# Last output step split into three PSUM pieces so that the final update and store overlap the matmuls

A Trainium2 kernel in raw Bass, reviewed for correctness before it was run.

## The reference

~~~python
import numpy as np
import jax
import jax.numpy as jnp
def _softmax(x, axis=-1):
    return jax.nn.softmax(x, axis=axis)
def _gelu(x):
    return jax.nn.gelu(x, approximate=True)
def _silu(x):
    return jax.nn.silu(x)
def _sigmoid(x):
    return jax.nn.sigmoid(x)
def _layernorm(x, axis=-1, eps=1e-05):
    m = jnp.mean(x, axis=axis, keepdims=True)
    v = jnp.var(x, axis=axis, keepdims=True)
    return (x - m) / jnp.sqrt(v + eps)
def _scatter_add(tgt, idx, src, axis=0):
    return tgt.at[idx].add(src)
def _segment_sum(src, seg, n):
    return jax.ops.segment_sum(src, seg, n)
kernel_name = 'mk_xattn_seq_d2_seqx_r8_6285d1'
def setup_inputs(seed: int=0):
    np.random.seed(seed)
    _w = jnp.asarray
    def _rec_inputs():
        import jax
        import jax.numpy as jnp
        _rk = jax.random.key(seed)
        x = 0.0002279 + 0.9999 * jax.random.normal(jax.random.fold_in(_rk, 1), (4, 256, 512), jnp.float32)
        _lenS = 256 - jax.random.randint(jax.random.fold_in(_rk, 7), (4,), 0, max(1, 256 // 4) + 1, jnp.int32)
        _lenS2 = 1601 - jax.random.randint(jax.random.fold_in(_rk, 8), (4,), 0, max(1, 1601 // 4) + 1, jnp.int32)
        _ctx_4096P = jax.random.normal(jax.random.fold_in(_rk, 11), (4, 16, 512), jnp.float32)
        _ctx_4096c = jax.random.dirichlet(jax.random.fold_in(_rk, 511), 0.3 * jnp.ones((16,), jnp.float32), (4, 1601))
        _ctx_4096t = jnp.einsum('bsk,bkd->bsd', _ctx_4096c, _ctx_4096P)
        _ctx_4096t = _ctx_4096t * jax.lax.rsqrt(jnp.mean(jnp.square(_ctx_4096t)) + 1e-12) * 0.953939
        ctx_4096 = -0.000702761 + 1.00443 * (_ctx_4096t + 0.3 * jax.random.normal(jax.random.fold_in(_rk, 611), (4, 1601, 512), jnp.float32))
        fside_BxSxS_0 = -0.000132966 + 0.0502041 * jax.random.normal(jax.random.fold_in(_rk, 12), (4, 256, 256), jnp.float32)
        return (x, ctx_4096, fside_BxSxS_0)
    x, ctx_4096, fside_BxSxS_0 = _rec_inputs()
    def _L0_xattn_setup():
        import jax, jax.numpy as jnp
        import numpy as np
        K = 8
        NUM_BLOCKS = 4
        SLOPE = 0.01
        def _lrelu(x):
            return jnp.where(x >= 0, x, SLOPE * x)
        def _knn_indices(xyz, k):
            sq = jnp.sum(xyz * xyz, axis=1)
            d2 = sq[:, :, None] + sq[:, None, :] - 2.0 * jnp.einsum('bdn,bdm->bnm', xyz, xyz)
            _, idx = jax.lax.top_k(-d2, k)
            return idx
        def _group_point(p, idx_t):
            return jnp.take_along_axis(p[:, :, None, :], idx_t, axis=3)
        key = jax.random.key(seed)
        k1, k2, k3, k4 = jax.random.split(key, 4)
        b, n, d = (4, 512, 64)
        xyz = jax.random.normal(k1, (b, 3, n), dtype=jnp.float32)
        points = jax.random.normal(k2, (b, d, n), dtype=jnp.float32)
        w_center = jax.random.normal(k3, (NUM_BLOCKS, d, d), dtype=jnp.float32) * 0.05
        w_neighbor = jax.random.normal(k4, (NUM_BLOCKS, d, d), dtype=jnp.float32) * 0.05
        return {'xyz': xyz, 'points': points, 'w_center': w_center, 'w_neighbor': w_neighbor}
    _L0_xattn_all = _L0_xattn_setup()
    _L0_xattn_in = {k: v for k, v in _L0_xattn_all.items() if k in ()}
    del _L0_xattn_all
    def _L1_xattn_setup():
        import jax, jax.numpy as jnp
        import numpy as np
        K = 8
        NUM_BLOCKS = 4
        SLOPE = 0.01
        def _lrelu(x):
            return jnp.where(x >= 0, x, SLOPE * x)
        def _knn_indices(xyz, k):
            sq = jnp.sum(xyz * xyz, axis=1)
            d2 = sq[:, :, None] + sq[:, None, :] - 2.0 * jnp.einsum('bdn,bdm->bnm', xyz, xyz)
            _, idx = jax.lax.top_k(-d2, k)
            return idx
        def _group_point(p, idx_t):
            return jnp.take_along_axis(p[:, :, None, :], idx_t, axis=3)
        key = jax.random.key(seed)
        k1, k2, k3, k4 = jax.random.split(key, 4)
        b, n, d = (4, 512, 64)
        xyz = jax.random.normal(k1, (b, 3, n), dtype=jnp.float32)
        points = jax.random.normal(k2, (b, d, n), dtype=jnp.float32)
        w_center = jax.random.normal(k3, (NUM_BLOCKS, d, d), dtype=jnp.float32) * 0.05
        w_neighbor = jax.random.normal(k4, (NUM_BLOCKS, d, d), dtype=jnp.float32) * 0.05
        return {'xyz': xyz, 'points': points, 'w_center': w_center, 'w_neighbor': w_neighbor}
    _L1_xattn_all = _L1_xattn_setup()
    _L1_xattn_in = {k: v for k, v in _L1_xattn_all.items() if k in ()}
    del _L1_xattn_all
    return {'x': x, 'ctx_4096': ctx_4096, 'fside_BxSxS_0': fside_BxSxS_0}
def reference(x, ctx_4096, fside_BxSxS_0):
    import jax
    import jax.numpy as jnp
    def _L0_xattn_ref(xyz, points, w_center, w_neighbor):
        import jax, jax.numpy as jnp
        import numpy as np
        K = 8
        NUM_BLOCKS = 4
        SLOPE = 0.01
        def _lrelu(x):
            return jnp.where(x >= 0, x, SLOPE * x)
        def _knn_indices(xyz, k):
            sq = jnp.sum(xyz * xyz, axis=1)
            d2 = sq[:, :, None] + sq[:, None, :] - 2.0 * jnp.einsum('bdn,bdm->bnm', xyz, xyz)
            _, idx = jax.lax.top_k(-d2, k)
            return idx
        def _group_point(p, idx_t):
            return jnp.take_along_axis(p[:, :, None, :], idx_t, axis=3)
        idx = _knn_indices(xyz, K)
        idx_t = jnp.transpose(idx, (0, 2, 1))[:, None, :, :]
        for i in range(NUM_BLOCKS):
            shortcut = points
            p = _lrelu(points)
            g = _group_point(p, idx_t)
            c = jnp.einsum('oi,bin->bon', w_center[i], p)
            gn = jnp.einsum('oi,bikn->bokn', w_neighbor[i], g)
            points = (c + gn.sum(axis=2)) / (K + 1.0) + shortcut
        return points
    def _L1_xattn_ref(xyz, points, w_center, w_neighbor):
        import jax, jax.numpy as jnp
        import numpy as np
        K = 8
        NUM_BLOCKS = 4
        SLOPE = 0.01
        def _lrelu(x):
            return jnp.where(x >= 0, x, SLOPE * x)
        def _knn_indices(xyz, k):
            sq = jnp.sum(xyz * xyz, axis=1)
            d2 = sq[:, :, None] + sq[:, None, :] - 2.0 * jnp.einsum('bdn,bdm->bnm', xyz, xyz)
            _, idx = jax.lax.top_k(-d2, k)
            return idx
        def _group_point(p, idx_t):
            return jnp.take_along_axis(p[:, :, None, :], idx_t, axis=3)
        idx = _knn_indices(xyz, K)
        idx_t = jnp.transpose(idx, (0, 2, 1))[:, None, :, :]
        for i in range(NUM_BLOCKS):
            shortcut = points
            p = _lrelu(points)
            g = _group_point(p, idx_t)
            c = jnp.einsum('oi,bin->bon', w_center[i], p)
            gn = jnp.einsum('oi,bikn->bokn', w_neighbor[i], g)
            points = (c + gn.sum(axis=2)) / (K + 1.0) + shortcut
        return points
    x = _L0_xattn_ref(ctx_4096, x, fside_BxSxS_0, fside_BxSxS_0)
    x = _L1_xattn_ref(ctx_4096, x, fside_BxSxS_0, fside_BxSxS_0)
    return x
_drawn_inputs = setup_inputs
def setup_inputs(seed=0):
    import zlib
    import numpy as np
    out = dict(_drawn_inputs(seed))
    spreads = {}
    factors = {}
    for name, (base, spread) in spreads.items():
        noise = np.random.default_rng([zlib.crc32(name.encode()), seed]).standard_normal(out[name].shape)
        drawn = base * np.exp(spread * noise) if base else spread * noise
        out[name] = jnp.asarray(drawn.astype(out[name].dtype))
    for name, factor in factors.items():
        out[name] = (out[name] * factor).astype(out[name].dtype)
    return out
~~~

## The kernel before

This version passed the check below.

~~~python
import concourse.bass as bass
from concourse import mybir
from contextlib import ExitStack
def knn_blocks_kernel(nc: bass.Bass, x: bass.AP, ctx_4096: bass.AP, fside: bass.AP, out: bass.AP):
    fp32 = mybir.dt.float32
    fp32r = mybir.dt.float32r
    bf16 = mybir.dt.bfloat16
    ALU = mybir.AluOpType
    ACT = mybir.ActivationFunctionType
    P = 128
    B, C, N = x.shape
    POINT_DIM = ctx_4096.shape[1]
    BLOCKS = fside.shape[0]
    LAYERS = 2 * BLOCKS
    K = 8
    SLOPE = 0.01
    CH = C // P
    NB = N // P
    KT = POINT_DIM // P
    HALF = P // 2
    LAST = KT * P + HALF
    TAKEN = -3.4028234663852886e38
    CHUNKS = [range(0, 4), range(4, 8), range(8, KT)]
    LOADS = [(0, 1, 0), (1, 1, 0), (2, 2, 0), (4, 4, 1), (8, 4, 2)]
    assert KT == 12 and LAST == POINT_DIM - 1 and NB == 4 and CH == 2 and K == 8
    es = ExitStack()
    with es:
        def sb(name, shape, dt):
            return es.enter_context(nc.sbuf_tensor(name, shape, dt))
        def sem(name):
            return es.enter_context(nc.semaphore(name))
        points = sb("points", [P, KT, N], fp32)
        rest = sb("rest", [P, N], fp32)
        hi_lo = sb("hi_lo", [P, N], fp32r)
        lo_hi = sb("lo_hi", [P, N], fp32r)
        last_row = sb("last_row", [P, B, N], fp32)
        last_col = sb("last_col", [P, B, NB], fp32)
        gram = sb("gram", [P, NB, N], fp32)
        dist = sb("dist", [P, NB, N], fp32)
        half_diag = sb("half_diag", [P, N], fp32)
        diag_hi = sb("diag_hi", [P, N], fp32r)
        diag_lo = sb("diag_lo", [P, N], fp32r)
        half_sq = sb("half_sq", [P, NB], fp32)
        top8 = sb("top8", [P, NB, K], fp32)
        marked = sb("marked", [P, NB, N], fp32)
        nbr = sb("nbr", [P, NB, N], bf16)
        adj = sb("adj", [P, B, NB, N], fp32r)
        ident = sb("ident", [P, P], fp32)
        ident_b = sb("ident_b", [P, P], bf16)
        ones = sb("ones", [P, P], fp32r)
        eye_wide = sb("eye_wide", [P, 2 * N - P], fp32)
        w_raw = sb("w_raw", [P, BLOCKS, CH, C], fp32)
        w_t = sb("w_t", [P, BLOCKS, CH, C], fp32)
        state = sb("state", [P, B, CH, N], fp32)
        relu = sb("relu", [P, B, CH, N], fp32)
        y_hi = sb("y_hi", [P, 2, NB, C], fp32r)
        y_lo = sb("y_lo", [P, 2, NB, C], fp32r)
        bank = [es.enter_context(nc.psum_tensor(f"bank{i}", [P, N], fp32)) for i in range(8)]
        SQ_BANK, LOW_BANKS, TR_BANKS = 4, (5, 4), (4, 5)
        Y_BANKS = ((0, 1), (2, 3))
        OUT_BANKS = ((6, 7), (4, 5))
        FIRST_OUT_BANKS = ((6, 7), (6, 7))
        points_in = [sem(f"points_in_{n}") for n in range(len(LOADS))]
        rest_in = sem("rest_in")
        last_in = sem("last_in")
        w_in = sem("w_in")
        x_in = [sem(f"x_in_{b}") for b in range(B)]
        stored = sem("stored")
        eye_zeroed = sem("eye_zeroed")
        consts_ready = sem("consts_ready")
        last_col_ready = sem("last_col_ready")
        rest_hi_ready = sem("rest_hi_ready")
        rest_ready = sem("rest_ready")
        w_turned = sem("w_turned")
        w_ready = sem("w_ready")
        chunk_used = sem("chunk_used")
        gram_done = sem("gram_done")
        gram_ready = sem("gram_ready")
        diag_ready = sem("diag_ready")
        diag_hi_ready = sem("diag_hi_ready")
        diag_split = sem("diag_split")
        sq_row_ready = sem("sq_row_ready")
        dist_ready = sem("dist_ready")
        low_turned = sem("low_turned")
        low_copied = sem("low_copied")
        marked_ready = sem("marked_ready")
        nbr_ready = sem("nbr_ready")
        nbr_turned = sem("nbr_turned")
        adj_ready = sem("adj_ready")
        relu_ready = sem("relu_ready")
        y_done = sem("y_done")
        y_hi_ready = sem("y_hi_ready")
        y_lo_ready = sem("y_lo_ready")
        out_done = sem("out_done")
        state_ready = sem("state_ready")
        block = es.enter_context(nc.Block())
        @block.sync
        def _(sp):
            def load_points(b, n):
                first, tiles, _ = LOADS[n]
                src = ctx_4096[b, 0:KT * P, :].rearrange("(p t) c -> p t c", t=KT)
                sp.dma_start(points[:, first:first + tiles, :], src[:, first:first + tiles, :])\
                  .then_inc(points_in[n], 16)
            def load_rest(b):
                for half in range(2):
                    sp.dma_start(rest[half * HALF:(half + 1) * HALF, :], ctx_4096[b, KT * P:LAST, :])\
                      .then_inc(rest_in, 16)
            for n in range(len(LOADS)):
                load_points(0, n)
            load_rest(0)
            sp.dma_start(w_raw[:, :, :, :], fside.rearrange("l (h p) i -> p l h i", p=P)).then_inc(w_in, 16)
            sp.dma_start(last_row[:, :, :], ctx_4096[:, LAST, :].partition_broadcast(P)).then_inc(last_in, 16)
            for b in range(B):
                sp.dma_start(state[:, b, :, :], x[b, :, :].rearrange("(h p) n -> p h n", p=P)).then_inc(x_in[b], 16)
            with sp.Fori(1, B) as b:
                for n, (_, _, chunk) in enumerate(LOADS):
                    if chunk < 2:
                        sp.wait_ge(chunk_used, b * 2 - 1 + chunk)
                    else:
                        sp.wait_ge(gram_done, b * NB)
                    load_points(b, n)
                load_rest(b)
            for b in range(B):
                for h in range(CH):
                    sp.wait_ge(state_ready, 2 * (B * (LAYERS - 1) + b) + h + 1)
                    sp.dma_start(out[b, h * P:(h + 1) * P, :], state[:, b, h, :]).then_inc(stored, 16)
            sp.wait_ge(stored, 16 * B * CH)
        @block.gpsimd
        def _(pool):
            pool.memset(ones[:, :].bitcast(fp32), 1.0).then_inc(consts_ready, 1)
            pool.memset(ident[:, :], 0.0).then_inc(eye_zeroed, 1)
            pool.memset(ident_b[:, :], 0.0).then_inc(eye_zeroed, 1)
            pool.memset(eye_wide[:, :], 0.0).then_inc(eye_zeroed, 1)
            pool.wait_ge(eye_zeroed, 3)
            for tile in (ident[:, :], ident_b[:, :], eye_wide[:, N - P:N]):
                pool.affine_select(out=tile, in_=tile, compare_op=ALU.not_equal, fill=1.0, base=0,
                                   pattern=[[-1, P]], channel_multiplier=1).then_inc(consts_ready, 1)
        @block.tensor
        def _(pe):
            def gram_rows(b, chunk, i, first_batch=False):
                for t in CHUNKS[chunk]:
                    if i == 0:
                        for n, (first, _, _) in enumerate(LOADS):
                            if first == t:
                                pe.wait_ge(points_in[n], 16 * (b + 1))
                    if t == 0 and not first_batch:
                        pe.wait_ge(gram_ready, b * NB - NB + i + 1)
                    mm = nc.tensor.matmul(bank[i][:, 0:N - i * P], points[:, t, i * P:(i + 1) * P],
                                          points[:, t, i * P:N], start=(t == 0), stop=False)
                if chunk == 2:
                    if i == 0:
                        pe.wait_ge(rest_ready, 2 * (b + 1))
                    for moving in (hi_lo, lo_hi):
                        mm = nc.tensor.matmul(bank[i][:, 0:N - i * P], hi_lo[:, i * P:(i + 1) * P],
                                              moving[:, i * P:N], start=False, stop=(moving is lo_hi))
                    mm.then_inc(gram_done, 1)
                elif i == NB - 1:
                    mm.then_inc(chunk_used, 1)
            def turn_weights(l):
                if l >= 2:
                    pe.wait_ge(w_ready, l - 1)
                for ih in range(CH):
                    for oh in range(CH):
                        mm = nc.tensor.transpose(bank[6 + l % 2][:, ih * C + oh * P:ih * C + (oh + 1) * P],
                                                 w_raw[:, l, oh, ih * P:(ih + 1) * P], ident[:, :])
                mm.then_inc(w_turned, 1)
            def square_row(b):
                pe.wait_ge(diag_split, b + 1)
                nc.tensor.matmul(bank[SQ_BANK][:, :], ones[:, :], diag_hi[:, :], start=True, stop=False)
                nc.tensor.matmul(bank[SQ_BANK][:, :], ones[:, :], diag_lo[:, :],
                                 start=False, stop=True).then_inc(sq_row_ready, 1)
            def turn_distances(b):
                pe.wait_ge(dist_ready, (b + 1) * NB)
                for i, at in ((1, 0), (2, P)):
                    for j in range(i):
                        mm = nc.tensor.transpose(bank[LOW_BANKS[0]][:, at + j * P:at + (j + 1) * P],
                                                 dist[:, j, i * P:(i + 1) * P], ident[:, :])
                mm.then_inc(low_turned, 1)
                for j in range(NB - 1):
                    mm = nc.tensor.transpose(bank[LOW_BANKS[1]][:, j * P:(j + 1) * P],
                                             dist[:, j, (NB - 1) * P:N], ident[:, :])
                mm.then_inc(low_turned, 1)
            def turn_neighbours(b):
                pe.wait_ge(nbr_ready, (b + 1) * NB)
                for g in range(2):
                    pair = bank[TR_BANKS[g]][:, :].bitcast(bf16)
                    for jj in range(2):
                        for i in range(NB):
                            mm = nc.tensor.transpose(pair[:, jj * N + i * P:jj * N + (i + 1) * P],
                                                     nbr[:, i, (2 * g + jj) * P:(2 * g + jj + 1) * P], ident_b[:, :])
                    mm.then_inc(nbr_turned, 1)
            def y_step(s, w, b):
                pe.wait_ge(relu_ready, s + 1)
                for q in range(NB):
                    dst = bank[Y_BANKS[b % 2][q // 2]][:, (q % 2) * C:(q % 2 + 1) * C]
                    for h in range(CH):
                        mm = nc.tensor.matmul(dst, relu[:, b, h, q * P:(q + 1) * P], w_t[:, w, h, :],
                                              start=(h == 0), stop=(h == CH - 1))
                    if q % 2:
                        mm.then_inc(y_done, 1)
            def out_step(s, b, banks):
                for h in range(CH):
                    for q in range(NB):
                        if h == 0 and q % 2 == 0:
                            pe.wait_ge(y_lo_ready, 2 * s + q // 2 + 1)
                        for part in (y_hi, y_lo):
                            mm = nc.tensor.matmul(bank[banks[h]][:, :], part[:, b % 2, q, h * P:(h + 1) * P],
                                                  adj[:, b, q, :], start=(q == 0 and part is y_hi),
                                                  stop=(q == NB - 1 and part is y_lo))
                    mm.then_inc(out_done, 1)
            for i in range(NB):
                gram_rows(0, 0, i, first_batch=True)
            for i in range(NB):
                gram_rows(0, 1, i, first_batch=True)
            pe.wait_ge(consts_ready, 4)
            pe.wait_ge(w_in, 16)
            turn_weights(0)
            turn_weights(1)
            gram_rows(0, 2, 0, first_batch=True)
            turn_weights(2)
            turn_weights(3)
            for i in range(1, NB):
                gram_rows(0, 2, i, first_batch=True)
            with pe.Fori(0, B - 1) as before:
                for i in range(2):
                    gram_rows(before + 1, 0, i)
                square_row(before)
                for i in range(2, NB):
                    gram_rows(before + 1, 0, i)
                gram_rows(before + 1, 1, 0)
                turn_distances(before)
                for i in range(1, NB):
                    gram_rows(before + 1, 1, i)
                gram_rows(before + 1, 2, 0)
                turn_neighbours(before)
                for i in range(1, NB):
                    gram_rows(before + 1, 2, i)
                pe.wait_ge(adj_ready, 2 * before + 2)
            pe.wait_ge(w_ready, BLOCKS)
            pe.wait_ge(gram_ready, (B - 1) * NB + 2)
            y_step(0, 0, 0)
            square_row(B - 1)
            pe.wait_ge(gram_ready, B * NB)
            y_step(1, 0, 1)
            turn_distances(B - 1)
            out_step(0, 0, FIRST_OUT_BANKS[0])
            y_step(2, 0, 2)
            pe.wait_ge(state_ready, 2)
            out_step(1, 1, FIRST_OUT_BANKS[1])
            y_step(3, 0, 3)
            pe.wait_ge(state_ready, 4)
            out_step(2, 2, FIRST_OUT_BANKS[0])
            turn_neighbours(B - 1)
            with pe.Fori(1, LAYERS) as l:
                for b in range(B):
                    y_step(l * B + b, l % BLOCKS, b)
                    if b == 0:
                        pe.wait_ge(adj_ready, 2 * B)
                    pe.wait_ge(state_ready, 2 * (l * B + b) - 2 * 2)
                    out_step(l * B + b - 1, (b - 1) % B, OUT_BANKS[(b - 1) % 2])
            pe.wait_ge(state_ready, 2 * (LAYERS * B - 2))
            out_step(LAYERS * B - 1, B - 1, OUT_BANKS[1])
        @block.scalar
        def _(act):
            def rest_high(b, first_batch=False):
                act.wait_ge(rest_in, 32 * (b + 1))
                if not first_batch:
                    act.wait_ge(gram_done, b * NB)
                for half, tile in enumerate((hi_lo, lo_hi)):
                    at = slice(half * HALF, (half + 1) * HALF)
                    nc.scalar.copy(tile[at, :], rest[at, :]).then_inc(rest_hi_ready, 1)
            def copy_low(b):
                act.wait_ge(low_turned, 2 * b + 1)
                nc.scalar.copy(dist[:, 1, 0:P], bank[LOW_BANKS[0]][:, 0:P]).then_inc(low_copied, 1)
                nc.scalar.copy(dist[:, 2, 0:2 * P], bank[LOW_BANKS[0]][:, P:3 * P]).then_inc(low_copied, 1)
                act.wait_ge(low_turned, 2 * b + 2)
                nc.scalar.copy(dist[:, 3, 0:3 * P], bank[LOW_BANKS[1]][:, 0:3 * P]).then_inc(low_copied, 1)
            def copy_adj(b):
                for g in range(2):
                    act.wait_ge(nbr_turned, 2 * b + g + 1)
                    nc.scalar.copy(adj[:, b, 2 * g:2 * g + 2, :],
                                   bank[TR_BANKS[g]][:, :].bitcast(bf16).rearrange("p (j n) -> p j n", j=2))\
                        .then_inc(adj_ready, 1)
            def y_high(s, b):
                for g in range(2):
                    act.wait_ge(y_done, 2 * s + g + 1)
                    nc.scalar.copy(y_hi[:, b % 2, 2 * g:2 * g + 2, :],
                                   bank[Y_BANKS[b % 2][g]][:, :].rearrange("p (q o) -> p q o", q=2))\
                        .then_inc(y_hi_ready, 1)
            rest_high(0, first_batch=True)
            for l in range(BLOCKS):
                act.wait_ge(w_turned, l + 1)
                nc.scalar.copy(w_t[:, l, :, :], bank[6 + l % 2][:, :].rearrange("p (h o) -> p h o", h=CH))\
                    .then_inc(w_ready, 1)
            with act.Fori(0, B - 1) as b:
                rest_high(b + 1)
                copy_low(b)
                copy_adj(b)
            y_high(0, 0)
            y_high(1, 1)
            copy_low(B - 1)
            y_high(2, 2)
            y_high(3, 3)
            copy_adj(B - 1)
            with act.Fori(1, LAYERS) as l:
                for b in range(B):
                    y_high(l * B + b, b)
        @block.vector
        def _(dve):
            def make_relu(b):
                nc.vector.scalar_tensor_tensor(relu[:, b, :, :], state[:, b, :, :], SLOPE, state[:, b, :, :],
                                               op0=ALU.mult, op1=ALU.max).then_inc(relu_ready, 1)
            def last_columns():
                for b in range(B):
                    for i in range(NB):
                        nc.vector.scalar_tensor_tensor(marked[:, b, i * P:(i + 1) * P], last_row[:, b, i * P:(i + 1) * P], 1.0, ident[:, :],
                                                       op0=ALU.mult, op1=ALU.mult,
                                                       accum_out=last_col[:, b, i:i + 1]).then_inc(last_col_ready, 1)
            def rest_low(b):
                for half, (high, low) in enumerate(((hi_lo, lo_hi), (lo_hi, hi_lo))):
                    at = slice(half * HALF, (half + 1) * HALF)
                    dve.wait_ge(rest_hi_ready, 2 * b + half + 1)
                    nc.vector.tensor_tensor(low[at, :], rest[at, :], high[at, :].bitcast(fp32), ALU.subtract)\
                        .then_inc(rest_ready, 1)
            def gram_and_diagonals(b):
                for i in range(NB):
                    dve.wait_ge(gram_done, b * NB + i + 1)
                    nc.vector.scalar_tensor_tensor(gram[:, i, i * P:N], last_row[:, b, i * P:N], last_col[:, b, i:i + 1],
                                                   bank[i][:, 0:N - i * P], op0=ALU.mult, op1=ALU.add)\
                        .then_inc(gram_ready, 1)
                    dve.wait_ge(gram_ready, b * NB + i + 1)
                    nc.vector.scalar_tensor_tensor(half_diag[:, i * P:(i + 1) * P], gram[:, i, i * P:(i + 1) * P], -0.5,
                                                   ident[:, :], op0=ALU.mult, op1=ALU.mult,
                                                   accum_out=half_sq[:, i:i + 1]).then_inc(diag_ready, 1)
                dve.wait_ge(diag_ready, b * NB + NB)
                nc.vector.tensor_copy(diag_hi[:, :], half_diag[:, :]).then_inc(diag_hi_ready, 1)
                dve.wait_ge(diag_hi_ready, b + 1)
                nc.vector.tensor_tensor(diag_lo[:, :], half_diag[:, :], diag_hi[:, :].bitcast(fp32), ALU.subtract)\
                    .then_inc(diag_split, 1)
            def distances(b):
                dve.wait_ge(sq_row_ready, b + 1)
                for i in range(NB):
                    nc.vector.scalar_tensor_tensor(dist[:, i, i * P:N], bank[SQ_BANK][:, i * P:N], half_sq[:, i:i + 1],
                                                   gram[:, i, i * P:N], op0=ALU.add, op1=ALU.add)\
                        .then_inc(dist_ready, 1)
                dve.drain()
            def neighbours(b, i):
                nc.vector.max(top8[:, i, :], dist[:, i, :])
                dve.drain()
                nc.vector.match_replace(marked[:, i, :], top8[:, i, :], dist[:, i, :], TAKEN).then_inc(marked_ready, 1)
                if i < NB - 1:
                    dve.wait_ge(low_copied, b * (NB - 1) + i + 1)
                dve.wait_ge(marked_ready, b * NB + i + 1)
                nc.vector.scalar_tensor_tensor(nbr[:, i, :], marked[:, i, :], TAKEN,
                                               eye_wide[:, N - (i + 1) * P:2 * N - (i + 1) * P],
                                               op0=ALU.is_equal, op1=ALU.add).then_inc(nbr_ready, 1)
            def y_low(s, b):
                for g in range(2):
                    dve.wait_ge(y_hi_ready, 2 * s + g + 1)
                    nc.vector.tensor_tensor(y_lo[:, b % 2, 2 * g:2 * g + 2, :],
                                            bank[Y_BANKS[b % 2][g]][:, :].rearrange("p (q o) -> p q o", q=2),
                                            y_hi[:, b % 2, 2 * g:2 * g + 2, :].bitcast(fp32),
                                            ALU.subtract).then_inc(y_lo_ready, 1)
            def update(s, b, banks):
                for h in range(CH):
                    dve.wait_ge(out_done, 2 * s + h + 1)
                    nc.vector.scalar_tensor_tensor(state[:, b, h, :], bank[banks[h]][:, :], 1.0 / (K + 1),
                                                   state[:, b, h, :], op0=ALU.mult, op1=ALU.add)\
                        .then_inc(state_ready, 1)
            def update_and_relu(s, b, banks):
                update(s, b, banks)
                dve.wait_ge(state_ready, 2 * s + 2)
                make_relu(b)
            rest_low(0)
            dve.wait_ge(consts_ready, 4)
            dve.wait_ge(last_in, 16)
            last_columns()
            for b in range(B):
                dve.wait_ge(x_in[b], 16)
                make_relu(b)
            dve.wait_ge(last_col_ready, B * NB)
            with dve.Fori(0, B - 1) as b:
                gram_and_diagonals(b)
                rest_low(b + 1)
                distances(b)
                for i in range(NB):
                    neighbours(b, i)
            gram_and_diagonals(B - 1)
            y_low(0, 0)
            distances(B - 1)
            y_low(1, 1)
            neighbours(B - 1, 0)
            neighbours(B - 1, 1)
            update_and_relu(0, 0, FIRST_OUT_BANKS[0])
            y_low(2, 2)
            neighbours(B - 1, 2)
            update_and_relu(1, 1, FIRST_OUT_BANKS[1])
            y_low(3, 3)
            neighbours(B - 1, 3)
            update_and_relu(2, 2, FIRST_OUT_BANKS[0])
            with dve.Fori(1, LAYERS) as l:
                for b in range(B):
                    y_low(l * B + b, b)
                    update_and_relu(l * B + b - 1, (b - 1) % B, OUT_BANKS[(b - 1) % 2])
            update(LAYERS * B - 1, B - 1, OUT_BANKS[1])
_INS = ['x', 'ctx_4096', 'fside_BxSxS_0']
_OUTS = [((4, 256, 512), 'float32')]
def kernel(**inputs):
    import numpy as _np
    import concourse.bacc as _bacc
    from concourse import mybir as _mybir
    from concourse.bass_utils import run_bass_kernel_spmd as _run
    nc = _bacc.Bacc("TRN2", target_bir_lowering=False, num_devices=1)
    arrays, args = {}, []
    for name in _INS:
        a = _np.ascontiguousarray(inputs[name])
        arrays[f"in_{name}_dram"] = a
        args.append(nc.dram_tensor(f"in_{name}_dram", a.shape, _mybir.dt.from_np(a.dtype), kind="ExternalInput").ap())
    for i, (shape, dtype) in enumerate(_OUTS):
        dt = _mybir.dt.from_np(_np.dtype(dtype))
        args.append(nc.dram_tensor(f"out_{i}_dram", shape, dt, kind="ExternalOutput").ap())
    knn_blocks_kernel(nc, *args)
    r = _run(nc, [arrays], core_ids=[0])
    return r.results[0]["out_0_dram"]
~~~

## The change

The tail of the kernel is a serial chain for the last batch of the last layer: matmuls into PSUM, a vector update, then a store. The change describes each output step as a list of pieces `(h, cols, bank)` and gives the final step three of them, splitting its second half by columns. Each half then has its own PSUM bank, so the vector engine can update and the sync queue can store one part while the tensor engine still computes the next. All other steps keep their two full-width pieces and their banks.

~~~diff
--- before.py
+++ after.py
@@ -57,10 +57,14 @@
         y_lo = sb("y_lo", [P, 2, NB, C], fp32r)
         bank = [es.enter_context(nc.psum_tensor(f"bank{i}", [P, N], fp32)) for i in range(8)]
         SQ_BANK, LOW_BANKS, TR_BANKS = 4, (5, 4), (4, 5)
         Y_BANKS = ((0, 1), (2, 3))
-        OUT_BANKS = ((6, 7), (4, 5))
-        FIRST_OUT_BANKS = ((6, 7), (6, 7))
+        ALL = slice(0, N)
+        EVEN_OUT = ((0, ALL, 6), (1, ALL, 7))
+        ODD_OUT = ((0, ALL, 4), (1, ALL, 5))
+        OUT = (EVEN_OUT, ODD_OUT)
+        FIRST_OUT = (EVEN_OUT, EVEN_OUT)
+        LAST_OUT = ((0, ALL, 4), (1, slice(0, N // 2), 5), (1, slice(N // 2, N), 6))
         points_in = [sem(f"points_in_{n}") for n in range(len(LOADS))]
         rest_in = sem("rest_in")
         last_in = sem("last_in")
         w_in = sem("w_in")
@@ -119,13 +123,13 @@
                     else:
                         sp.wait_ge(gram_done, b * NB)
                     load_points(b, n)
                 load_rest(b)
-            for b in range(B):
-                for h in range(CH):
-                    sp.wait_ge(state_ready, 2 * (B * (LAYERS - 1) + b) + h + 1)
-                    sp.dma_start(out[b, h * P:(h + 1) * P, :], state[:, b, h, :]).then_inc(stored, 16)
-            sp.wait_ge(stored, 16 * B * CH)
+            stores = [(b, *piece) for b in range(B) for piece in (OUT[b % 2] if b < B - 1 else LAST_OUT)]
+            for n, (b, h, cols, _) in enumerate(stores):
+                sp.wait_ge(state_ready, 2 * B * (LAYERS - 1) + n + 1)
+                sp.dma_start(out[b, h * P:(h + 1) * P, cols], state[:, b, h, cols]).then_inc(stored, 16)
+            sp.wait_ge(stored, 16 * len(stores))
         @block.gpsimd
         def _(pool):
             pool.memset(ones[:, :].bitcast(fp32), 1.0).then_inc(consts_ready, 1)
             pool.memset(ident[:, :], 0.0).then_inc(eye_zeroed, 1)
@@ -197,16 +201,16 @@
                         mm = nc.tensor.matmul(dst, relu[:, b, h, q * P:(q + 1) * P], w_t[:, w, h, :],
                                               start=(h == 0), stop=(h == CH - 1))
                     if q % 2:
                         mm.then_inc(y_done, 1)
-            def out_step(s, b, banks):
-                for h in range(CH):
+            def out_step(s, b, pieces):
+                for n, (h, cols, to) in enumerate(pieces):
                     for q in range(NB):
-                        if h == 0 and q % 2 == 0:
+                        if n == 0 and q % 2 == 0:
                             pe.wait_ge(y_lo_ready, 2 * s + q // 2 + 1)
                         for part in (y_hi, y_lo):
-                            mm = nc.tensor.matmul(bank[banks[h]][:, :], part[:, b % 2, q, h * P:(h + 1) * P],
-                                                  adj[:, b, q, :], start=(q == 0 and part is y_hi),
+                            mm = nc.tensor.matmul(bank[to][:, cols], part[:, b % 2, q, h * P:(h + 1) * P],
+                                                  adj[:, b, q, cols], start=(q == 0 and part is y_hi),
                                                   stop=(q == NB - 1 and part is y_lo))
                     mm.then_inc(out_done, 1)
             for i in range(NB):
                 gram_rows(0, 0, i, first_batch=True)
@@ -242,25 +246,25 @@
             square_row(B - 1)
             pe.wait_ge(gram_ready, B * NB)
             y_step(1, 0, 1)
             turn_distances(B - 1)
-            out_step(0, 0, FIRST_OUT_BANKS[0])
+            out_step(0, 0, FIRST_OUT[0])
             y_step(2, 0, 2)
             pe.wait_ge(state_ready, 2)
-            out_step(1, 1, FIRST_OUT_BANKS[1])
+            out_step(1, 1, FIRST_OUT[1])
             y_step(3, 0, 3)
             pe.wait_ge(state_ready, 4)
-            out_step(2, 2, FIRST_OUT_BANKS[0])
+            out_step(2, 2, FIRST_OUT[0])
             turn_neighbours(B - 1)
             with pe.Fori(1, LAYERS) as l:
                 for b in range(B):
                     y_step(l * B + b, l % BLOCKS, b)
                     if b == 0:
                         pe.wait_ge(adj_ready, 2 * B)
                     pe.wait_ge(state_ready, 2 * (l * B + b) - 2 * 2)
-                    out_step(l * B + b - 1, (b - 1) % B, OUT_BANKS[(b - 1) % 2])
+                    out_step(l * B + b - 1, (b - 1) % B, OUT[(b - 1) % 2])
             pe.wait_ge(state_ready, 2 * (LAYERS * B - 2))
-            out_step(LAYERS * B - 1, B - 1, OUT_BANKS[1])
+            out_step(LAYERS * B - 1, B - 1, LAST_OUT)
         @block.scalar
         def _(act):
             def rest_high(b, first_batch=False):
                 act.wait_ge(rest_in, 32 * (b + 1))
@@ -360,16 +364,16 @@
                     nc.vector.tensor_tensor(y_lo[:, b % 2, 2 * g:2 * g + 2, :],
                                             bank[Y_BANKS[b % 2][g]][:, :].rearrange("p (q o) -> p q o", q=2),
                                             y_hi[:, b % 2, 2 * g:2 * g + 2, :].bitcast(fp32),
                                             ALU.subtract).then_inc(y_lo_ready, 1)
-            def update(s, b, banks):
-                for h in range(CH):
-                    dve.wait_ge(out_done, 2 * s + h + 1)
-                    nc.vector.scalar_tensor_tensor(state[:, b, h, :], bank[banks[h]][:, :], 1.0 / (K + 1),
-                                                   state[:, b, h, :], op0=ALU.mult, op1=ALU.add)\
+            def update(s, b, pieces):
+                for n, (h, cols, at) in enumerate(pieces):
+                    dve.wait_ge(out_done, 2 * s + n + 1)
+                    nc.vector.scalar_tensor_tensor(state[:, b, h, cols], bank[at][:, cols], 1.0 / (K + 1),
+                                                   state[:, b, h, cols], op0=ALU.mult, op1=ALU.add)\
                         .then_inc(state_ready, 1)
-            def update_and_relu(s, b, banks):
-                update(s, b, banks)
+            def update_and_relu(s, b, pieces):
+                update(s, b, pieces)
                 dve.wait_ge(state_ready, 2 * s + 2)
                 make_relu(b)
             rest_low(0)
             dve.wait_ge(consts_ready, 4)
@@ -390,20 +394,20 @@
             distances(B - 1)
             y_low(1, 1)
             neighbours(B - 1, 0)
             neighbours(B - 1, 1)
-            update_and_relu(0, 0, FIRST_OUT_BANKS[0])
+            update_and_relu(0, 0, FIRST_OUT[0])
             y_low(2, 2)
             neighbours(B - 1, 2)
-            update_and_relu(1, 1, FIRST_OUT_BANKS[1])
+            update_and_relu(1, 1, FIRST_OUT[1])
             y_low(3, 3)
             neighbours(B - 1, 3)
-            update_and_relu(2, 2, FIRST_OUT_BANKS[0])
+            update_and_relu(2, 2, FIRST_OUT[0])
             with dve.Fori(1, LAYERS) as l:
                 for b in range(B):
                     y_low(l * B + b, b)
-                    update_and_relu(l * B + b - 1, (b - 1) % B, OUT_BANKS[(b - 1) % 2])
-            update(LAYERS * B - 1, B - 1, OUT_BANKS[1])
+                    update_and_relu(l * B + b - 1, (b - 1) % B, OUT[(b - 1) % 2])
+            update(LAYERS * B - 1, B - 1, LAST_OUT)
 _INS = ['x', 'ctx_4096', 'fside_BxSxS_0']
 _OUTS = [((4, 256, 512), 'float32')]
 def kernel(**inputs):
     import numpy as _np
~~~

## The check

The check is the build for the chip, then a run in the instruction-level simulator with its race detector on. The run must end, and the outputs must be finite and agree with the reference within bounds. The ways it can end:

A. it passes
B. a data race: two accesses to the same memory (SBUF, PSUM or DRAM) that nothing orders, a PSUM bank conflict among them
C. a semaphore race: a wait that different increments can meet, or an increment or clear that is not ordered with a wait and can change what the wait sees
D. deadlock or hang: instructions wait on each other for ever, whether the build finds the cycle, the simulator stops, or the run times out
E. NaN or inf turns up in an output or on the way
F. wrong values: finite, but they differ from the reference by more than the check allows
G. a read of memory that was never written or still holds another tile's data, or an access out of bounds
H. the build refuses the kernel: no space, an operand or instruction that the hardware rules do not allow, or a check of the builder such as low-precision accumulation
I. the chip stops the program with an error

## The review, before the run

The only step whose behaviour changes is the last, s = LAYERS*B - 1 = 31 with b = 3. The rest is a rewrite of `banks[h]` into pieces.

**Semaphore counts.**
- `out_done` gains two increments per step for s = 0..30, which is 62, and then three more. `update` waits for `2 * s + n + 1`, so 63, 64 and 65 at s = 31. These match.
- `state_ready` also reaches 62 after step 30 and 65 at the end. The store list has 2+2+2+3 = 9 entries and waits for 56+n+1, so 57..65. Piece order is the same on the tensor, vector and sync engines.
- `stored` ends at 16*9 = 144, which is `16 * len(stores)`. Only the total is waited for.
- The three-piece step is the last one, so no later `2 * s` formula is shifted. No hang is visible.

**Shapes and values.**
- The matmul output `bank[to][:, cols]` and the moving operand `adj[:, b, q, cols]` have equal widths, 512 or 256.
- Each piece opens its own group with `start` and lies inside one bank. The two column halves cover 0..511 once.
- `update` reads the same columns of the same bank that the matmuls wrote. The stores use the same slices.
- Numerics are unchanged.

**Banks 4 and 5 at step 31.** Their last reader is update(29), which uses ODD_OUT. The tensor engine waits `pe.wait_ge(state_ready, 2 * (LAYERS * B - 2))`, which is 60. Steps 0..29 contribute exactly 60, so these banks are free. This wait was right for the old pair of banks.

**Bank 6 at step 31.** This is the least trustworthy place. LAST_OUT sends its third piece to bank 6, but step 30 has b = 2 and uses EVEN_OUT, `(0, ALL, 6)` and `(1, ALL, 7)`. Bank 6 therefore holds step 30's h = 0 result until update(30) reads it. That read signals `state_ready` = 61, and the unchanged wait stops at 60.

Other orderings could still cover it:
- The remaining waits inside `out_step(31)` are on `y_lo_ready`, 63 and 64. In the last trip the vector engine runs `y_low(l * B + b, b)` for s = 31 before `update_and_relu(l * B + b - 1, ...)` for s = 30. Reaching 64 says nothing about update(30).
- `out_done` orders the tensor engine before the vector engine, which is the wrong direction for this write-after-read.
- The sync engine waits for 61 before a store, but nothing flows from it back to the tensor engine.

So the matmuls of `(1, slice(N // 2, N), 6)` and the vector read of `bank[6][:, 0:512]` in update(30) have no ordering path. The overlap is columns 256..511 on all partitions. The Trainium skill's PSUM page adds that a tensor write and a vector read in one bank and quadrant collide even at different columns.

In time, the read probably finishes first. It may start at `out_done` 61. The tensor engine must still run eight matmuls into bank 7, eight into bank 4 and eight half-width ones into bank 5 before it reaches bank 6. Values would likely come out right, but no wait guarantees it, and a detector that follows semaphores will report it. Waiting for 61 before the third piece would close the gap.

**Other overlaps.** While the tensor engine writes bank 5 the vector engine reads bank 4. While it writes bank 6 the vector engine reads bank 5. These are separate banks. The `state` slices of step 31 are disjoint, and each store waits for its own increment.

Chances: A 6%, B 89%, C 1%, D 1%, E 0.5%, F 1%, G 0.5%, H 1%, I 0%.

Forecast: B

## The result

The version failed with a data race.

~~~text
PsumBankConflict: PSUM bank conflict (core 0): PE WRITE(bank6) and the earlier DVE READ(bank6) both use PSUM bank 6, partitions 0-31, and nothing orders them: the earlier instruction is DVE instruction #287 and engine PE is only synchronized with DVE instructions through #286. Two engines may not access one 2048-byte PSUM bank within the same 32-partition quadrant at the same time, reads included and whether or not their bytes overlap (here partitions 0-127 on DVE and 0-127 on PE): the bank is one single-ported RAM per partition and the hardware does not arbitrate. On trn2 the NEFF runs to completion and NRT reports TRAINIUM_NC_ERROR_TYPE_PSUM_COLLISION (NRT_EXEC_COMPLETED_WITH_ERR, code 1004), a colliding read can return corrupted data and a colliding Activation or DVE write is mostly dropped; measured for every pairing of a PE write, an Activation read or write and a DVE read or write in one block, clean across quadrants and across banks. Order the two with a semaphore wait, or put them on different banks. (neuron-cc's scheduler fences such pairs, in a pass concourse does not run; Tile serializes the accesses to each PSUM bank.)
Prior Instruction I-1144 : DVE TensorScalarPtr wait:S[out_done]>=R[DVE_tmp_1117] out=[dt.float32@state_set+2048:[[4096, 128], [1, 512]]] in=[dt.float32@bank6_set:[[512, 128], [1, 512]], 0.1111111111111111, dt.float32@state_set+2048:[[4096, 128], [1, 512]]] op0=AluOpType.mult reverse0=False op1=AluOpType.add reverse1=False apply_transpose=False is_tensor_scalar_addr=False is_scalar_tensor_tensor=True is_tensor_tensor_scan=False negate_second_output=False  update:S[state_ready]++1
Current Instruction I-675 :  PE Matmult out=[dt.float32@bank6_set+256:[[512, 128], [1, 256]]] in=[dt.float32r@adj_set+6400:[[8192, 128], [1, 256]], dt.float32r@y_hi_set+1152:[[2048, 128], [1, 128]]] start_tensor_calc=True stop_tensor_calc=False tile_size=(128, 128) tile_position=(0, 0) 
~~~

## The repair

A later version passed the same check. Against the failing version:

~~~diff
--- before.py
+++ after.py
@@ -63,7 +63,7 @@
         ODD_OUT = ((0, ALL, 4), (1, ALL, 5))
         OUT = (EVEN_OUT, ODD_OUT)
         FIRST_OUT = (EVEN_OUT, EVEN_OUT)
-        LAST_OUT = ((0, ALL, 4), (1, slice(0, N // 2), 5), (1, slice(N // 2, N), 6))
+        LAST_OUT = ((0, ALL, 4), (1, slice(0, N // 2), 5), (1, slice(N // 2, N), 0))
         points_in = [sem(f"points_in_{n}") for n in range(len(LOADS))]
         rest_in = sem("rest_in")
         last_in = sem("last_in")
~~~

## Why

The fault is the third piece of `LAST_OUT = ((0, ALL, 4), (1, slice(0, N // 2), 5), (1, slice(N // 2, N), 6))`, combined with a wait that was left as it was. The final `out_step` runs at step 31. Before it the tensor engine waits `pe.wait_ge(state_ready, 2 * (LAYERS * B - 2))`, which is 60. Steps 0 to 29 give two `state_ready` increments each, so 60 says that update(29) is finished and says nothing of update(30). That suited the old target, banks 4 and 5, whose last reader is update(29). Step 30 has b = 2, uses `EVEN_OUT`, and so puts its first half into bank 6.

The operands in the message name both sides.

- **Reader.** The DVE instruction has `state_set+2048` and 512 columns. A state row is 4096 elements with 1024 per batch, so this is b = 2, h = 0, with bank 6 as input. Within the loop, `state_ready` 60 covers every earlier occurrence of it. The unordered one is step 30, in the trip l = 7, b = 3.
- **Writer.** The tensor instruction writes `bank6_set+256` with 256 columns. It reads `adj_set+6400`, which is 3*2048 + 256, so b = 3, q = 0, column 256. It also reads `y_hi_set+1152`, which is 1024 + 128, so buffer 1, q = 0, h = 1. It is the first matmul of the third piece.

In that last trip the vector engine runs the two subtractions of `y_low` for step 31 and then update(30). The tensor engine waits for `y_lo_ready` 63 and 64, which reach the second subtraction. The next DVE instruction is the read of bank 6, which raises `state_ready` to 61, and nobody on the tensor engine waits for 61. This fits the tool's boundary: synchronised through #286, while the reader is #287.

The repair changes one number, bank 6 to bank 0 in `LAST_OUT`. The matmuls and the vector update both take the bank from this tuple, so they stay in agreement. Bank 0 last held the first half of the y product of step 30, because `Y_BANKS[0]` is (0, 1); step 31 uses banks 2 and 3. Its readers are the scalar copy in `y_high` and the subtraction in `y_low` for step 30, g = 0. The subtraction waits for `y_hi_ready` 61 and then raises `y_lo_ready` to 61. `out_step` for step 30 has already waited for `y_lo_ready` 61 on the tensor engine, so both readers are finished before the tensor engine reaches the last step.

This cures the fault, because an existing chain of waits covers the new bank, and the repaired version passed. The store list, the renumbered `n + 1` waits and the column slices were left untouched, and they play no part in the fault.

Another repair is to keep bank 6 and make the tensor engine wait for `state_ready` 61 before the third piece. It is not run.

The failing run stopped at the conflict, so its outputs were never compared. It does not settle whether they would have been right.

## On a chip

It could do harm: by the Trainium skill's PSUM page, a tensor write and a vector read in one bank and quadrant at the same time raise `PSUM_COLLISION`, and the colliding read can return wrong data. By the code, once `y_lo_ready` is 64 the tensor engine still has at least four full-width and eight half-width matmuls before it writes bank 6, so the read may well finish first. Nothing shown measures that timing on a chip.

## The review in hindsight

The review was right. The step that decided it was to count what `state_ready` 60 covers for each bank separately, and to see that the step-30 update of bank 6 "signals `state_ready` = 61, and the unchanged wait stops at 60". It then closed the other routes. Its remark that `y_lo_ready` 64 says nothing about update(30) agrees with the tool's boundary between #286 and #287.

One part is loose. The margin was counted from `out_done` 61, as eight matmuls into bank 7, eight into bank 4 and eight into bank 5. The vector engine must first finish `y_low` for step 31, which comes earlier in its program. Both engines are held to that point, since the tensor engine waits for `y_lo_ready` 64 before q = 2 of the first piece. From there only four full-width and eight half-width matmuls are certain to lie ahead of the write. The guaranteed margin is thus smaller than stated, and the forecast is unaffected.

## What to carry to other kernels

When a step is given another PSUM bank, find the last access to that bank by each other engine and check that the waits on the writing engine, directly or through a chain, reach that access. A wait computed for the old banks need not carry over, and a wait on a neighbouring instruction of the same engine may stop one instruction short. Before adding a wait, check whether some other bank's last accesses are already covered by an existing chain of waits, as bank 0's were here.
